# A change to a kernel

A Trainium2 kernel in raw Bass. Each change is traced through the code before it is run; then its result is given, and at the end why.

## The inputs

From the reference program:

~~~python
kernel_name = 'mk_seq_preln_d2_jaxref_r8_9f4d85'
~~~

The reference program's inputs, by name, type and shape:

~~~text
L0_attn_hidden_states: float32 [1, 1024, 256]
L0_attn_Wq: float32 [256, 256]
L0_attn_Wk: float32 [256, 256]
L0_attn_Wv: float32 [256, 256]
L0_attn_Wo: float32 [256, 256]
L0_attn_gamma: float32 [16]
L0_attn_beta: float32 [16]
L0_ffn_router_weight: float32 [16, 256]
L0_ffn_e_bias: float32 [16]
L0_ffn_w_up: float32 [16, 256, 128]
L0_ffn_w_down: float32 [16, 128, 256]
L0_ffn_shared_up: float32 [256, 512]
L0_ffn_shared_down: float32 [512, 256]
L1_attn_wq_down: float32 [256, 192]
L1_attn_wq_nope: float32 [192, 2048]
L1_attn_wq_rope: float32 [192, 1024]
L1_attn_wkv_down: float32 [256, 64]
L1_attn_wv_up: float32 [64, 3072]
L1_attn_wk_nope: float32 [64, 2048]
L1_attn_wk_rope: float32 [64, 1024]
L1_attn_wo: float32 [3072, 256]
L1_ffn_gate_w: float32 [704, 256]
L1_ffn_up_w: float32 [704, 256]
L1_ffn_down_w: float32 [256, 704]
L1_ffn_gate_s: float32 [704]
L1_ffn_up_s: float32 [704]
L1_ffn_down_s: float32 [256]
~~~

## The kernel

This version passes the check below. Parts that the changes do not touch are left out, as marked.

~~~python
import numpy as np
import concourse.bass as bass
from concourse import mybir
from contextlib import ExitStack
F32 = mybir.dt.float32
F32R = mybir.dt.float32r
BF16 = mybir.dt.bfloat16
ALU = mybir.AluOpType
ACT = mybir.ActivationFunctionType
AX = mybir.AxisListType
P = 128
T = 1024
NT = T // P
D = 256
NC = D // P
EPS = 1e-5
H0, D0 = 16, 16
SLOTS = 8
NSH = 4
NR = 16
NE = NSH + NR
# ... lines 22 to 24 left out
DN, DR = 128, 64
QR, KVR = 192, 64
DV = DN + DR
SCALE = 1.0 / float(DN + DR) ** 0.5
# ... lines 29 to 32 left out
def build(nc, x, consts, wqkv, wo0, wr, up, down, wd, wqn, wkn, wqr, wkr, wv, wo1, rope, gu, gsus, dnw, ds, out,
          stop_after=99, dbg=None):
    ctx = ExitStack()
    with ctx:
# ... lines 37 to 41 left out
        X, XN, XTH, XTL = place(0, ("X", [P, NT, D], F32), ("XN", [P, NT, D], F32),
                                ("XTH", [P, NC, T], F32R), ("XTL", [P, NC, T], F32R))
        (IDF, IDB, MASKB, CST, STAT, MV, VE, RSTD, HALF, ROPE, WRR, WRH, WRL, RT, CMB, GSUS, DS) = place(
            32, ("IDF", [P, P], F32), ("IDB", [P, P], BF16), ("MASKB", [P, P], BF16), ("CST", [P, 208], F32),
            ("STAT", [P, NT, 6], F32), ("MV", [P, NT, 2], F32), ("VE", [P, 64], F32), ("RSTD", [P, 64], F32),
            ("HALF", [P, 64], F32), ("ROPE", [P, 2, NT, DR], F32), ("WRR", [P, NC, NR], F32),
            ("WRH", [P, NC, NR], F32R), ("WRL", [P, NC, NR], F32R), ("RT", [P, 8, P], F32),
            ("CMB", [P, NT, NE], F32), ("GSUS", [P, 2, NF], F32), ("DS", [P, D], F32))
        Y, SQ, WC, WS, BETAC, BH, BL, ONE = place(
            48, ("Y", [P, NT, 2, H0, D0], F32), ("SQ", [P, 2, 2 * H0, D0], F32), ("WC", [P, NC, 2 * D], F32),
            ("WS", [P, NC * 2 * H0 + 1], F32), ("BETAC", [1, 2, D0], F32), ("BH", [1, 2 * D], F32R),
# ... lines 53 to 56 left out
        SLT, VA = place(108, ("SLT", [P, 2, NT, H0, SLOTS, D0], BF16), ("VA", [P, NT, H0, D0 + 1], F32))
        VS, SD = place(181, ("VS", [P, NT, 2, H0], F32), ("SD", [P, NT, 2, H0], F32))
        AT, VR = place(181, ("AT", [P, 2, 2304], F32), ("VR", [P, 2, NT, D0 + 1], F32))
        (OT4,) = place(16, ("OT4", [P, H0 // 4, T], F32))
        STK = place(88, ("STK", [P, 2, 2, T], BF16))[0]
        (OT0,) = place(108, ("OT0", [P, NC, T], F32))
        UP, DOWN = place(48, ("UP", [P, NE, NC, MI], F32), ("DOWN", [P, NE, D], F32))
# ... lines 64 to 86 left out
        PS = ctx.enter_context(nc.psum_tensor("PS", [P, 8, 512], F32))
        made = {}
        def sem(name):
            if name not in made:
                made[name] = ctx.enter_context(nc.semaphore(name))
            return made[name]
        loads = {}
        def mm3(o, left, right, start=True, stop=True):
            (lh, ll), (rh, rl) = left, right
            nc.tensor.matmul(o, lh, rh, start=start, stop=False)
            nc.tensor.matmul(o, lh, rl, start=False, stop=False)
            return nc.tensor.matmul(o, ll, rh, start=False, stop=stop)
        def f(ap):
            return ap.bitcast(F32)
# ... lines 101 to 114 stand in the diff
                g = slice(2 * j, 2 * j + 2)
                nc.gpsimd.tensor_scalar(VE[:, g], MV[:, g, 1], 1.0, EPS, ALU.mult, ALU.add).then_inc(sem(f"ln{k}_ve"), 1)
                pool.wait_ge(sem(f"ln{k}_ve"), j + 1)
# ... lines 118 to 127 stand in the diff
            pe.wait_ge(sem(f"ln{k}_xn"), 2 * j + 2)
            if j >= 2:
                pe.wait_ge(sem(f"ln{k}_lo"), j - 1)
            bank = PS[:, banks[j % 2], :].rearrange("p (c t) -> p c t", c=NC)
            for i in range(2):
                for c in range(NC):
                    last = nc.tensor.transpose(bank[:, c, i * P:(i + 1) * P],
                                               XN[:, 2 * j + i, c * P:(c + 1) * P], IDF[:, :])
            last.then_inc(sem(f"ln{k}_tr"), 1)
        def ln_act(act, k, banks):
            for j in range(NT // 2):
# ... lines 139 to 151 stand in the diff
            pool.wait_ge(sem(name), value)
            pool.sem_inc(sem("pool_waited"), 1)
        def tile(tt):
            return slice(tt * P, (tt + 1) * P)
        def qk_bank(tt):
            return PS[:, 2 + tt % 6, :]
        BASE = [0, 1, 3, 6]
        NB = 4
        OPS, SPB = 4, (6, 7)
        LN_BANKS = (0, 1)
        def l0_scores(pe, h, p, g):
            for j in range(g + 1):
                n = BASE[g] + j
                if not (isinstance(h, int) and 10 * h + n < NB):
# ... lines 166 to 171 left out
        def l0_stack(pe, h, qk):
            if not (isinstance(h, int) and 2 * h + qk == 0):
                pe.wait_ge(sem("l0_stke"), 2 * h + qk)
            for tt in range(NT):
                last = nc.tensor.matmul(PS[:, SPB[tt // 4], (tt % 4) * P:(tt % 4 + 1) * P],
                                        SLT[:, qk, tt, bass.ds(h, 1), :, :].rearrange("p o s d -> p (o s d)"),
                                        IDB[:, :], start=True, stop=True)
            last.then_inc(sem("l0_stk"), 1)
        def l0_av(pe, h, p, g):
# ... lines 181 to 183 left out
            if not (isinstance(h, int) and h == 0 and g < 2):
                pe.wait_ge(sem("l0_oev"), 4 * h + g - 1)
            at = AT[:, g % 2, 0:2048].rearrange("p (s t) -> p s t", s=8)
            o = PS[0:D0 + 1, OPS + g % 2, 0:256]
# ... lines 188 to 222 left out
        def dve_stack_out(dve, h, p, qk):
            dve.wait_ge(sem("l0_stk"), 2 * h + qk + 1)
            if not (isinstance(h, int) and h < 2):
# ... lines 226 to 228 left out
        def dve_values(dve, h, p):
            if not (isinstance(h, int) and h < 2):
                dve.wait_ge(sem("l0_av"), 4 * (h - 1))
            nc.vector.tensor_copy(VR[:, p], VA[:, :, bass.ds(h, 1), :].rearrange("p t o e -> p t (o e)"))\
                .then_inc(sem("l0_vr"), 1)
        def dve_out(dve, h, r, g):
            dve.wait_ge(sem("l0_av"), 4 * h + g + 1)
            dst = OT4[32 * r:32 * r + D0 + 1, :, :].rearrange("p q t -> p (q t)")
            nc.vector.tensor_copy(dst[:, bass.ds((h - r) * (T // 4) + 256 * g, 256)], PS[0:D0 + 1, OPS + g % 2, 0:256])\
# ... lines 238 to 250 left out
        def loop_heads4(eng, one):
            one(0, 0, first=True)
            with eng.Fori(0, (H0 - 4) // 4) as i:
# ... lines 254 to 256 left out
            one(H0 - 3, 1)
            one(H0 - 2, 2)
            one(H0 - 1, 3, final=True)
        def loop_heads(eng, one):
            one(0, 0, first=True)
            with eng.Fori(0, H0 // 2 - 1) as i:
                one(2 * i + 1, 1)
                one(2 * i + 2, 0)
            one(H0 - 1, 1, final=True)
        def moe_split(pool, e, p):
            if not (isinstance(e, int) and e < 2):
                pool_wait(pool, "m_up", 2 * e - 2)
            src = UP[:, bass.ds(e, 1), :, :].rearrange("p o c i -> p (o c) i")
            nc.gpsimd.tensor_copy(UPH[:, p], src).then_inc(sem("m_hi"), 1)
            pool_wait(pool, "m_hi", 2 * e + 1)
            nc.gpsimd.tensor_tensor(UPL[:, p], src, f(UPH[:, p]), ALU.subtract).then_inc(sem("m_split"), 1)
            if not (isinstance(e, int) and e < 2):
                pool_wait(pool, "m_dn", 4 * e - 4)
            src = DOWN[:, bass.ds(e, 1), :].rearrange("p o d -> p (o d)")
            nc.gpsimd.tensor_copy(DNH[:, p], src).then_inc(sem("m_hi"), 1)
            pool_wait(pool, "m_hi", 2 * e + 2)
            nc.gpsimd.tensor_tensor(DNL[:, p], src, f(DNH[:, p]), ALU.subtract).then_inc(sem("m_dsplit"), 1)
        def moe_up(pe, e, p):
            pe.wait_ge(sem("m_split"), e + 1)
            for n in range(2):
                if not (isinstance(e, int) and e < 2):
                    pe.wait_ge(sem("m_relu"), 2 * (e - 2) + n + 1)
                for c in range(NC):
                    last = mm3(PS[:, 2 * p + n, :], (UPH[:, p, c, :], UPL[:, p, c, :]),
                               xt(c, slice(512 * n, 512 * n + 512)), start=(c == 0), stop=(c == NC - 1))
                last.then_inc(sem("m_up"), 1)
        def moe_down(pe, e, p):
            for b in range(4):
# ... lines 290 to 293 left out
                if not (isinstance(e, int) and e < 1):
                    pe.wait_ge(sem("m_acc"), 8 * (e - 1) + 2 * b + 2)
                for i in range(2):
                    last = mm3(PS[:, 4 + b, 256 * i:256 * i + 256], (AH[:, p, tile(2 * b + i)], AL[:, p, tile(2 * b + i)]),
                               (DNH[:, p, :], DNL[:, p, :]))
                last.then_inc(sem("m_dn"), 1)
        def moe_act(act, e, p):
            for n in range(2):
                act.wait_ge(sem("m_up"), 2 * e + n + 1)
                if not (isinstance(e, int) and e < 1):
                    act.wait_ge(sem("m_al"), 2 * e - 1 + n)
                nc.scalar.activation(RELU[:, n, :], PS[:, 2 * p + n, :], ACT.Relu).then_inc(sem("m_relu"), 1)
                act.wait_ge(sem("m_relu"), 2 * e + n + 1)
                if not (isinstance(e, int) and e < 2):
                    act.wait_ge(sem("m_dn"), 4 * e - 4)
                nc.scalar.activation(AH[:, p, 512 * n:512 * n + 512], RELU[:, n, :], ACT.Square).then_inc(sem("m_ah"), 1)
                act.wait_ge(sem("m_ah"), 2 * e + n + 1)
                nc.scalar.activation(RELU[:, n, :], RELU[:, n, :], ACT.Square).then_inc(sem("m_sq"), 1)
        def moe_lo(dve, e, p):
            for n in range(2):
# ... lines 314 to 330 stand in the diff
            pe.wait_ge(sem("ld_prod"), 64)
            for half in range(2):
                for m, (r0, r1) in enumerate(((0, P), (P, QR))):
                    bank = 2 * m + half
                    for i in range(8):
                        last = nc.tensor.matmul(PS[0:r1 - r0, bank, 64 * i:64 * i + 64], WQN[:, 8 * half + i, r0:r1],
                                                WKN[:, 8 * half + i, :], start=True, stop=True)
                last.then_inc(sem("p_wn"), 1)
            pe.wait_ge(sem("m_acc"), 8 * NE)
# ... lines 340 to 346 left out
        def l1_products_out(act):
            for half in range(2):
                act.wait_ge(sem("p_wn"), half + 1)
                cols = slice(H1 * DR + 512 * half, H1 * DR + 512 * half + 512)
                nc.scalar.copy(WRN[:, 0, cols], PS[:, half, :]).then_inc(sem("wn"), 1)
                nc.scalar.copy(WRN[0:QR - P, 1, cols], PS[0:QR - P, 2 + half, :]).then_inc(sem("wn"), 1)
# ... lines 353 to 356 left out
        LN2_BANKS = (6, 7)
        def l1_latents(pe):
# ... lines 359 to 361 left out
            for n in range(2):
                pe.wait_ge(sem("ln2_lo"), 2 * n + 2)
                for m in range(2):
                    for c in range(NC):
                        last = mm3(PS[:, 2 * m + n, :], (WDH[:, c, tile(m)], WDL[:, c, tile(m)]),
                                   xt(c, slice(512 * n, 512 * n + 512)), start=(c == 0), stop=(c == NC - 1))
                    last.then_inc(sem("lat"), 1)
            for tt in range(NT):
                for c in range(NC):
                    last = mm3(PS[:, 4, tt * KVR:(tt + 1) * KVR], xt(c, tile(tt)),
# ... lines 372 to 394 left out
        def l1_rotate(dve, tt):
            co = ROPE[:, 0, tt, :].unsqueeze(1).to_broadcast([P, H1, DR])
            h = DR // 2
            for name, banks, buf, ready in (("q_rot", (0, 2), TQ, 3 * tt + 1), ("k_rot", (4, 6), TK, 3 * tt + 3)):
# ... lines 399 to 401 left out
                src = PS[:, banks[0]:banks[1], :].rearrange("p b (h d) -> p (b h) d", d=DR)
                a, b = (buf[:, i, :].rearrange("p (h d) -> p h d", d=DR) for i in range(2))
                nc.vector.tensor_tensor(a, src, co, ALU.mult).then_inc(sem(name), 1)
                for j in range(2):
                    si = ROPE[:, 1, tt, j * h:(j + 1) * h].unsqueeze(1).to_broadcast([P, H1, h])
                    nc.vector.tensor_tensor(b[:, :, j * h:(j + 1) * h], src[:, :, (1 - j) * h:(2 - j) * h], si,
                                            ALU.mult).then_inc(sem(name), 1)
        def l1_sums(pool, tt):
# ... lines 410 to 414 left out
            for e, cols in ((0, slice(0, DR)), (1, slice(2 * P - DR, 2 * P))):
                nc.gpsimd.tensor_tensor(dst[:, :, cols], a[:, :, e], b[:, :, e], ALU.add).then_inc(sem("q_sum"), 1)
# ... lines 417 to 419 left out
            nc.gpsimd.tensor_tensor(KTOK[:, tt % 2, :], TK[:, 0, :], TK[:, 1, :], ALU.add).then_inc(sem("k_sum"), 1)
# ... lines 421 to 426 left out
        def l1_transpose(pe, tt):
            pe.wait_ge(sem("q_sum"), 2 * tt + 2)
            pe.wait_ge(sem("q_un"), tt + 1)
            for g in range(6):
# ... lines 431 to 436 left out
                for i in range(4):
                    col = (4 * (g % 4) + i) * P
                    last = nc.tensor.transpose(PS[:, 6 + g % 2, i * P:(i + 1) * P], src[:, tt % 2, col:col + P], IDF[:, :])
                last.then_inc(sem("q_tr" if g < 4 else "k_tr"), 1)
        def l1_transposed(act, tt):
            for g in range(6):
                act.wait_ge(sem("q_tr" if g < 4 else "k_tr"), 4 * tt + g + 1 if g < 4 else 2 * tt + g - 3)
                dst = (QT if g < 4 else KT)[:, 4 * (g % 4):4 * (g % 4) + 4, tile(tt)]
                nc.scalar.activation(dst, PS[:, 6 + g % 2, :].rearrange("p (h t) -> p h t", h=4), ACT.Copy,
                                     scale=SCALE if g < 4 else 1.0).then_inc(sem("qk_t"), 1)
# ... lines 447 to 455 left out
        def back(h, n, k, total):
            if n - k >= 0:
                return h, n - k
            return None if isinstance(h, int) and h == 0 else (h - 1, n - k + total)
# ... lines 460 to 490 left out
        def a_transpose(pe, h, i):
            pe.wait_ge(sem("a_p"), 8 * h + i + 1)
            tt, w = ORDER[i], p_view(i)
            for b in range(1 + tt // 4):
# ... lines 495 to 497 left out
                for sb in range(4 * b, min(tt + 1, 4 * b + 4)):
                    last = nc.tensor.transpose(PS[:, PT_BANKS + n % 2, tile(sb % 4)], w[:, tile(sb)], IDF[:, :])
# ... lines 500 to 529 left out
        def ring_rows(p):
            return slice(0, DR) if p == 0 else slice(DR, P)
        def key_rows(h, p):
            return KT[ring_rows(p), :, :].rearrange("p q t -> p (q t)")[:, bass.ds((h - p) * (T // 2), T)]
        def a_hi(act, h, p, what):
            if not (isinstance(h, int) and h < 2):
                act.wait_ge(sem("a_s"), 8 * (h - 1))
            if what == 0:
                nc.scalar.copy(QH[:, p, :], QT[:, bass.ds(h, 1), :].rearrange("p o t -> p (o t)"))\
# ... lines 539 to 543 left out
        def a_lo(pool, h, p):
            r = ring_rows(p)
            pool_wait(pool, "a_hi", 2 * h + 1)
            nc.gpsimd.tensor_tensor(QL[:, p, :], QT[:, bass.ds(h, 1), :].rearrange("p o t -> p (o t)"),
                                    f(QH[:, p, :]), ALU.subtract).then_inc(sem("a_lo"), 1)
            pool.wait_ge(sem("a_hi"), 2 * h + 2)
            pool_wait(pool, "a_lo", 2 * h + 1)
            nc.gpsimd.tensor_tensor(KL[r, p, :], key_rows(h, p), f(KH[r, p, :]), ALU.subtract).then_inc(sem("a_lo"), 1)
            pool_wait(pool, "a_lo", 2 * h + 2)
        def a_exp(act, h, i):
# ... lines 554 to 556 left out
            col = bass.ds(8 * h + ORDER[i], 1)
            nc.scalar.activation(p_view(i), s_view(i), ACT.Exp, bias=NM[:, col], accum_out=LS[:, col])\
# ... lines 559 to 566 left out
        def a_max(dve, h, i):
            dve.wait_ge(sem("a_s"), 8 * h + i + 1)
            nc.vector.tensor_reduce(NM[:, bass.ds(8 * h + ORDER[i], 1)], s_view(i), axis=AX.X, op=ALU.max, negate=True)\
                .then_inc(sem("a_m"), 1)
        def a_out(dve, h, i, p):
            dve.wait_ge(sem("a_o"), 8 * h + i + 1)
            c = ORDER[i] * P + p * KVR
            nc.vector.tensor_copy(QT[:, bass.ds(h - p, 1), c:c + KVR].rearrange("p o d -> p (o d)"),
# ... lines 575 to 582 left out
        def a_weights_sum(dve, h):
            dve.wait_ge(sem("a_p"), 8 * h + 8)
            nc.vector.reciprocal(RL[:, bass.ds(8 * h, NT)], LS[:, bass.ds(8 * h, NT)]).then_inc(sem("a_rl"), 1)
        def a_normalise(pool, h, p):
            pool_wait(pool, "a_rl", h + 1)
            pool_wait(pool, "a_n", 8 * h + 8)
            o = QT[:, bass.ds(h - p, 1), :].rearrange("p o (t d) -> p (o t) d", d=P)[:, :, p * KVR:(p + 1) * KVR]
            nc.gpsimd.tensor_tensor(o, o, RL[:, bass.ds(8 * h, NT)].unsqueeze(2).to_broadcast([P, NT, KVR]),
                                    ALU.mult).then_inc(sem("a_on"), 1)
        def o1_banks(tt):
            return (0, 1) if tt % 2 == 0 else (4, 5)
        def o1_transpose(pe, tt):
# ... lines 595 to 597 left out
            for q in range(H1 // 2):
                last = nc.tensor.transpose(PS[:, o1_banks(tt)[q // 4], tile(q % 4)],
                                           QT[:, 2 * q, tile(tt)], IDF[:, :])
                if q % 4 == 3:
                    last.then_inc(sem("o1_tr"), 1)
        def o1_project(pe, tt):
            pe.wait_ge(sem("o1_ta"), tt + 1)
            pe.wait_ge(sem("o1_td"), tt + 1)
            if tt >= 2:
                pe.wait_ge(sem("x3"), tt - 1)
# ... lines 608 to 619 left out
        LN3_BANKS = (6, 7)
        def ff_split(pool, k):
# ... lines 622 to 625 left out
            nc.gpsimd.tensor_tensor(GUL[:, k % 2], GU[:, k], f(GUH[:, k % 2]), ALU.subtract).then_inc(sem("ff_w"), 1)
        def ff_up(pe, k):
# ... lines 628 to 630 left out
            for j in range(2):
                for n in range(2):
                    if k == 0:
                        pe.wait_ge(sem("ln3_lo"), 2 * n + 2)
                    for c in range(NC):
                        last = mm3(PS[:, 4 * (k % 2) + 2 * j + n, :],
                                   (GUH[:, k % 2, NC * j + c, :], GUL[:, k % 2, NC * j + c, :]),
                                   xt(c, slice(512 * n, 512 * n + 512)), start=(c == 0), stop=(c == NC - 1))
# ... lines 639 to 641 left out
            return PS[:, b:b + 2, :].rearrange("p b n -> p (b n)")
        def ff_act(act, k):
            act.wait_ge(sem("ff_gu"), k + 1)
            if k >= 2:
                act.wait_ge(sem("ff_h"), k - 1)
            nc.scalar.activation(EX[:, k % 2, :], gu_banks(k, 0), ACT.Silu, scale=GSUS[:, 0, k:k + 1])\
                .then_inc(sem("ff_ex"), 1)
        def ff_gate(dve, k):
# ... lines 650 to 667 stand in the diff
            hi = RT[:, 4, 0:64].rearrange("p (g a) -> p g a", a=2)
            lo = RT[:, 4, 64:128].rearrange("p (g a) -> p g a", a=2)
            V.tensor_tensor(hi, s4[:, :, :, 0], s4[:, :, :, 1], ALU.max)
            step(V.tensor_tensor(lo, s4[:, :, :, 0], s4[:, :, :, 1], ALU.min))
            t1, t2, t3, gs = (RT[:, 5, 32 * k:32 * k + 32] for k in range(4))
            V.tensor_tensor(t1, hi[:, :, 0], hi[:, :, 1], ALU.max)
            V.tensor_tensor(t2, hi[:, :, 0], hi[:, :, 1], ALU.min)
            step(V.tensor_tensor(t3, lo[:, :, 0], lo[:, :, 1], ALU.max))
            step(V.tensor_tensor(t2, t2, t3, ALU.max))
            step(V.tensor_tensor(gs, t1, t2, ALU.add))
            g3 = gs.rearrange("p (t g) -> p t g", g=NGRP)
            other = g3.unsqueeze(2).to_broadcast([P, NT, NGRP, NGRP])
            own = g3.unsqueeze(3).to_broadcast([P, NT, NGRP, NGRP])
            gt = RT[:, 6, :].rearrange("p (t g o) -> p t g o", t=NT, g=NGRP)
            eq = RT[:, 7, :].rearrange("p (t g o) -> p t g o", t=NT, g=NGRP)
            V.tensor_tensor(gt, other, own, ALU.is_gt)
            step(V.tensor_tensor(eq, other, own, ALU.is_equal))
            tri = LTRI.unsqueeze(1).to_broadcast([P, NT, NR])
            step(V.tensor_tensor(RT[:, 7, :].rearrange("p (t e) -> p t e", t=NT),
                                 RT[:, 7, :].rearrange("p (t e) -> p t e", t=NT), tri, ALU.mult))
            step(V.tensor_tensor(RT[:, 6, :], RT[:, 6, :], RT[:, 7, :], ALU.add))
            step(V.reduce_sum(t1, RT[:, 6, :].rearrange("p (g o) -> p g o", o=NGRP), axis=AX.X))
            step(V.tensor_scalar(t1, t1, 1.5, None, ALU.is_lt))
            step(V.tensor_tensor(RT[:, 3, :].rearrange("p (g o) -> p g o", o=4),
                                 RT[:, 2, :].rearrange("p (g o) -> p g o", o=4),
                                 t1.unsqueeze(2).to_broadcast([P, 32, 4]), ALU.mult))
            key = KEY.unsqueeze(1).to_broadcast([P, NT, NR])
            m = RT[:, 4, 0:NT]
            sel = [r3(6), r3(7)]
            for n in range(2):
                step(V.reduce_max(m, ms, axis=AX.X))
                step(V.tensor_tensor(sel[n], ms, m.unsqueeze(2).to_broadcast([P, NT, NR]), ALU.is_equal))
                step(V.tensor_tensor(sel[n], sel[n], key, ALU.mult))
                step(V.reduce_max(m, sel[n], axis=AX.X))
                step(V.tensor_tensor(sel[n], sel[n], m.unsqueeze(2).to_broadcast([P, NT, NR]), ALU.is_equal))
                if n == 0:
                    step(V.scalar_tensor_tensor(out=ms, in0=sel[0], scalar=NEG, in1=ms, op0=ALU.mult, op1=ALU.add))
            step(V.tensor_tensor(sel[0], sel[0], sel[1], ALU.add))
            step(V.tensor_tensor(sc, sc, sel[0], ALU.mult))
            step(V.reduce_sum(m, sc, axis=AX.X))
            step(V.tensor_scalar(m, m, 1e-20, None, ALU.add))
            step(V.reciprocal(m, m))
            step(V.tensor_tensor(CMB[:, :, NSH:NE], sc, m.unsqueeze(2).to_broadcast([P, NT, NR]), ALU.mult))
        @block.sync
        def _(sp):
            def load(name, dst, src):
                sp.dma_start(dst, src).then_inc(sem("ld_" + name), 16)
            for j in range(2):
                load("x", X[:, 4 * j:4 * j + 4, :], x.rearrange("(t p) d -> p t d", p=P)[:, 4 * j:4 * j + 4, :])
# ... lines 717 to 721 left out
            load("ds", DS[:], ds)
# ... lines 723 to 726 left out
            sp.wait_ge(sem("x1"), NT)
# ... lines 728 to 737 left out
            for tt in range(NT):
                sp.wait_ge(sem("y"), tt + 1)
                sp.dma_start(out[tile(tt), :], XN[:, tt, :]).then_inc(sem("stored"), 16)
            sp.wait_ge(sem("stored"), 16 * NT)
        @block.gpsimd
        def _(pool):
            nc.gpsimd.memset(HALF[:], -0.5).then_inc(sem("half"), 1)
            nc.gpsimd.memset(IDF[:], 0.0).then_inc(sem("cst0"), 1)
            nc.gpsimd.memset(IDB[:], 0.0).then_inc(sem("cst0"), 1)
            nc.gpsimd.memset(MASKB[:], 0.0).then_inc(sem("cst0"), 1)
            nc.gpsimd.memset(VA[:, :, :, D0:D0 + 1], 1.0).then_inc(sem("ones"), 1)
            nc.gpsimd.memset(f(ONE[:]), 1.0).then_inc(sem("one"), 1)
            nc.gpsimd.memset(CMB[:, :, 0:NSH], 1.0).then_inc(sem("ones"), 1)
            pool.wait_ge(sem("cst0"), 3)
            for m in (IDF, IDB):
# ... lines 753 to 759 left out
            for g in range(4):
                pool.wait_ge(sem("l0_p1"), 2 * g + 2)
                for qk in range(2):
                    z = Y[:, 2 * g:2 * g + 2, qk]
                    nc.gpsimd.tensor_tensor(z, z, SLT[:, qk, 2 * g:2 * g + 2, :, 0, :], ALU.subtract)\
# ... lines 765 to 769 left out
            pool.wait_ge(sem("x1"), NT)
            moe_split(pool, 0, 0)
            moe_split(pool, 1, 1)
            with pool.Fori(1, NE // 2) as i:
                moe_split(pool, 2 * i, 0)
                moe_split(pool, 2 * i + 1, 1)
            pool.wait_ge(sem("m_dsplit"), NE)
# ... lines 777 to 795 left out
        def _(act):
# ... lines 797 to 801 left out
            nc.scalar.copy(BH[:], BETAC[:].unsqueeze(1).to_broadcast([1, H0, 2, D0])).then_inc(sem("beta_hi"), 1)
            act.wait_ge(sem("ld_wr"), 16)
            nc.scalar.copy(WRH[:], WRR[:]).then_inc(sem("wr_hi"), 1)
            ln_act(act, 0, LN_BANKS)
            for tt in range(NT):
# ... lines 807 to 809 left out
                nc.scalar.activation(SQ[:, tt % 2], qk_bank(tt).rearrange("p (n d) -> p n d", d=D0), ACT.Square)\
                    .then_inc(sem("l0_csq"), 1)
                nc.scalar.copy(VA[:, tt, :, 0:D0], PS[:, tt % 2, 0:D].rearrange("p (h d) -> p h d", h=H0))\
                    .then_inc(sem("l0_v"), 1)
                if tt % 2:
                    r = slice(tt - 1, tt + 1)
                    act.wait_ge(sem("l0_vs"), tt + 1)
                    nc.scalar.activation(SD[:, r, 0, :], VS[:, r, 0, :], ACT.Sqrt, scale=1.0).then_inc(sem("l0_sd"), 1)
                    nc.scalar.activation(SD[:, r, 1, :], VS[:, r, 1, :], ACT.Sqrt, scale=1.0 / D0)\
# ... lines 819 to 822 left out
                    nc.scalar.copy(SLT[:, qk, 2 * g:2 * g + 2, :, 0, :], Y[:, 2 * g:2 * g + 2, qk]).then_inc(sem("l0_p1"), 1)
            for g in range(4):
                act.wait_ge(sem("l0_r1"), 2 * g + 2)
                for qk, s in ((0, 1), (1, 3)):
                    nc.scalar.copy(SLT[:, qk, 2 * g:2 * g + 2, :, s, :], Y[:, 2 * g:2 * g + 2, qk]).then_inc(sem("l0_p2"), 1)
            loop_heads4(act, lambda h, r, first=False, **kw: act_head(act, h, r % 2, first))
            for j in range(4):
                act.wait_ge(sem("l0_ot"), j + 1)
                bank = PS[:, 6 + j % 2, :].rearrange("p (c t) -> p c t", c=NC)
# ... lines 832 to 838 stand in the diff
                moe_act(act, 2 * i, 0)
                moe_act(act, 2 * i + 1, 1)
            act.wait_ge(sem("ld_wd"), 16)
            nc.scalar.copy(WDH[:], WDR[:]).then_inc(sem("wd_hi"), 1)
            l1_products_out(act)
            ln_act(act, 2, LN2_BANKS)
            for n in range(2):
                act.wait_ge(sem("lat"), 2 * n + 1)
# ... lines 847 to 869 left out
            ln_act(act, 3, LN3_BANKS)
# ... lines 871 to 874 left out
        def _(dve):
            def x_loaded(tt):
# ... lines 877 to 880 left out
            wc = WC[:].rearrange("p c (n d) -> p c n d", d=D0)
            ws = WS[:, 0:NC * 2 * H0].rearrange("p (c n) -> p c n", c=NC)
            nc.vector.tensor_tensor(wc, WQR[:, :, 0:2 * D].rearrange("p c (n d) -> p c n d", d=D0),
                                    GAMMA.unsqueeze(1).unsqueeze(1).to_broadcast([P, NC, 2 * H0, D0]), ALU.mult)\
                .then_inc(sem("wc"), 1)
            nc.vector.reduce_sum(WS[0:1, NC * 2 * H0:NC * 2 * H0 + 1], BETA[0:1, :], axis=AX.X).then_inc(sem("betac"), 1)
            dve.wait_ge(sem("wc"), 1)
            nc.vector.reduce_sum(ws, wc, axis=AX.X).then_inc(sem("wc"), 1)
            dve.wait_ge(sem("betac"), 1)
            for q in range(2):
                nc.vector.scalar_tensor_tensor(
                    out=BETAC[:, q, :], in0=WS[0:1, NC * 2 * H0:NC * 2 * H0 + 1].to_broadcast([1, D0]),
                    scalar=-1.0 / D0, in1=BETA[0:1, :], op0=ALU.mult, op1=ALU.add).then_inc(sem("betac"), 1)
# ... lines 894 to 901 stand in the diff
                .then_inc(sem("wq_lo"), 1)
            dve.wait_ge(sem("beta_hi"), 1)
            nc.vector.tensor_tensor(BL[:].rearrange("p (h q d) -> p h q d", q=2, d=D0),
                                    BETAC[:].unsqueeze(1).to_broadcast([1, H0, 2, D0]),
                                    f(BH[:]).rearrange("p (h q d) -> p h q d", q=2, d=D0), ALU.subtract)\
# ... lines 907 to 913 stand in the diff
                    nc.vector.reduce_sum(VS[:, tt], SQ[:, tt % 2], axis=AX.X).then_inc(sem("l0_vr0"), 1)
                    dve.wait_ge(sem("l0_vr0"), tt + 1)
                    nc.vector.tensor_tensor(VS[:, tt], VS[:, tt], CST[:, 80:112].rearrange("p (q h) -> p q h", q=2),
                                            ALU.add).then_inc(sem("l0_vs"), 1)
                r = slice(2 * j, 2 * j + 2)
                dve.wait_ge(sem("l0_sd"), 2 * j + 2)
                nc.vector.reciprocal(SD[:, r], SD[:, r]).then_inc(sem("l0_rs"), 1)
                dve.wait_ge(sem("l0_rs"), j + 1)
                for tt in (2 * j, 2 * j + 1):
                    nc.vector.tensor_tensor(Y[:, tt].rearrange("p q h d -> p (q h) d"),
                                            qk_bank(tt).rearrange("p (n d) -> p n d", d=D0),
                                            SD[:, tt].rearrange("p q h -> p (q h)").unsqueeze(2)
                                            .to_broadcast([P, 2 * H0, D0]), ALU.mult).then_inc(sem("l0_z"), 1)
            for g in range(4):
                r = slice(2 * g, 2 * g + 2)
                dve.wait_ge(sem("l0_p2"), 2 * g + 2)
                nc.vector.tensor_tensor(SLT[:, 0, r, :, 2, :], Y[:, r, 0], SLT[:, 0, r, :, 1, :], ALU.subtract)\
                    .then_inc(sem("l0_p3"), 1)
                nc.vector.tensor_tensor(SLT[:, 1, r, :, 6, :], Y[:, r, 1], SLT[:, 1, r, :, 3, :], ALU.subtract)\
# ... lines 933 to 936 left out
                nc.vector.tensor_copy(th(k[:, :, :, 1:3]), th(k[:, :, :, 0:1]).to_broadcast([P, 32, 2, D0]))
                nc.vector.tensor_copy(th(k[:, :, :, 4:6]), th(k[:, :, :, 3:4]).to_broadcast([P, 32, 2, D0]))
                nc.vector.tensor_copy(th(q[:, :, :, 6:8]), th(q[:, :, :, 0:2]))
                dve.wait_ge(sem("l0_p3"), 2 * g + 2)
                nc.vector.tensor_copy(th(k[:, :, :, 7:8]), th(k[:, :, :, 6:7]))
                nc.vector.tensor_copy(th(q[:, :, :, 3:6]), th(q[:, :, :, 0:3])).then_inc(sem("l0_slots"), 1)
            dve_stack_out(dve, 0, 0, 0)
            dve_stack_out(dve, 0, 0, 1)
# ... lines 945 to 982 stand in the diff
            dve.wait_ge(sem("ld_rope"), 16)
            for tt in range(NT):
                l1_rotate(dve, tt)
            dve.wait_ge(sem("k_hi"), 1)
            nc.vector.tensor_tensor(KL[P - KVR:P, 0, :], LT[P - KVR:P, 1, :], f(KH[P - KVR:P, 0, :]), ALU.subtract)\
                .then_inc(sem("k_lo"), 1)
            dve.wait_ge(sem("k_hi"), 2)
            nc.vector.tensor_tensor(KL[0:KVR, 1, :], PB[0:KVR, 0, :], f(KH[0:KVR, 1, :]), ALU.subtract)\
                .then_inc(sem("k_lo"), 1)
            def one(h, p, first=False, final=False):
                for i in range(NT):
                    dve_unit(dve, h, p, i)
                    if i == 2 and not first:
                        a_weights_sum(dve, h - 1)
            loop_heads(dve, one)
            for i in range(NT - 3, NT):
                a_group_out(dve, H1 - 1, i, 0)
                a_out(dve, H1 - 1, i - 1, 1)
# ... lines 1001 to 1014 stand in the diff
            for tt in range(NT):
                dve.wait_ge(sem("ff_y"), tt + 1)
                nc.vector.tensor_tensor(XN[:, tt], PS[:, tt, 0:D], DS[:], ALU.mult).then_inc(sem("y_ds"), 1)
                dve.wait_ge(sem("y_ds"), tt + 1)
                nc.vector.tensor_tensor(XN[:, tt], XN[:, tt], X[:, tt], ALU.add).then_inc(sem("y"), 1)
        @block.tensor
        def _(pe):
            pe.wait_ge(sem("ident"), 3)
            for j in range(4):
                ln_pe(pe, 0, LN_BANKS, j)
# ... lines 1025 to 1027 left out
            for tt in range(NT):
# ... lines 1029 to 1033 left out
                for c in range(NC):
                    mm3(qk_bank(tt), xt(c, tile(tt)), (WQH[:, c, 0:2 * D], WQL[:, c, 0:2 * D]), start=(c == 0),
# ... lines 1036 to 1039 left out
                for c in range(NC):
                    last = mm3(PS[:, tt % 2, 0:D], xt(c, tile(tt)), (WQH[:, c, 2 * D:], WQL[:, c, 2 * D:]),
# ... lines 1042 to 1050 left out
            l0_av(pe, H0 - 1, 1, 3)
            pe.wait_ge(sem("l0_oev"), 4 * H0)
            for tt in range(NT):
                if tt >= 4:
                    pe.wait_ge(sem("l0_on"), tt - 3)
                for q in range(H0 // 4):
                    last = nc.tensor.transpose(PS[:, tt % 4, q * P:(q + 1) * P], OT4[:, q, tile(tt)], IDF[:, :])
                last.then_inc(sem("l0_tok"), 1)
            for j in range(4):
                pe.wait_ge(sem("l0_on"), 2 * j + 2)
                if j >= 2:
                    pe.wait_ge(sem("l0_oT"), j - 1)
                bank = PS[:, 6 + j % 2, :].rearrange("p (c t) -> p c t", c=NC)
                for i in range(2):
                    for c in range(NC):
                        last = nc.tensor.transpose(bank[:, c, i * P:(i + 1) * P],
                                                   XN[:, 2 * j + i, c * P:(c + 1) * P], IDF[:, :])
                last.then_inc(sem("l0_ot"), 1)
            pe.wait_ge(sem("ld_wo0"), 16)
            for tt in range(NT):
                pe.wait_ge(sem("l0_oT"), tt // 2 + 1)
                if tt >= 2:
                    pe.wait_ge(sem("x1"), tt - 1)
                for c in range(NC):
# ... lines 1075 to 1098 stand in the diff
                if j == 0:
                    pe.wait_ge(sem("w2"), 4)
                ln_pe(pe, 2, LN2_BANKS, j)
            l1_latents(pe)
            pe.wait_ge(sem("ld_wrn"), 32)
            pe.wait_ge(sem("wn0"), 1)
            for tt in range(NT):
                l1_project(pe, tt)
                if tt:
# ... lines 1108 to 1113 left out
                    pe_unit(pe, h, p, i)
            loop_heads(pe, one)
            for i in range(NT - 3, NT):
                a_transpose(pe, H1 - 1, i)
                a_values(pe, H1 - 1, i - 1)
            a_values(pe, H1 - 1, NT - 1)
            pe.wait_ge(sem("a_on"), H1)
            o1_transpose(pe, 0)
            for tt in range(NT):
                if tt + 1 < NT:
                    o1_transpose(pe, tt + 1)
                o1_project(pe, tt)
            for j in range(4):
                ln_pe(pe, 3, LN3_BANKS, j)
            for k in range(NF):
                ff_up(pe, k)
            pe.wait_ge(sem("ff_h"), NF)
            pe.wait_ge(sem("ld_dnw"), 16)
            for tt in range(NT):
                for k in range(NF):
                    last = nc.tensor.matmul(PS[:, tt, 0:D], HT[:, k, tile(tt)], DNW[:, k, :],
                                            start=(k == 0), stop=(k == NF - 1))
                last.then_inc(sem("ff_y"), 1)
def rope_tables():
    inv = 1.0 / (np.float32(10000.0) ** (np.arange(0, DR, 2, dtype=np.float32) / np.float32(DR)))
# ... lines 1139 to 1142 left out
def layout(i):
# ... lines 1144 to 1150 left out
    cst[:, 80:96], cst[:, 96:112] = EPS * D0, EPS * D0
# ... lines 1152 to 1156 left out
    up = np.concatenate([i["L0_ffn_shared_up"].reshape(D, NSH, MI).transpose(1, 0, 2), i["L0_ffn_w_up"]], 0)
    a["up"] = up.reshape(NE, NC, P, MI).transpose(2, 0, 1, 3)
    down = np.concatenate([i["L0_ffn_shared_down"].reshape(NSH, MI, D), i["L0_ffn_w_down"]], 0)
# ... lines 1160 to 1187 left out
    a["ds"] = np.broadcast_to(i["L1_ffn_down_s"], (P, D))
# ... lines 1189 to 1202 left out
~~~

## The check

Each version is built for the chip and then run in the instruction-level simulator with its race detector on. The run must end, and the outputs must be finite and agree with the reference within bounds. A version can fail by a data race, a semaphore race, a deadlock, NaN or inf, wrong values, a read of memory that it has not written, or a refusal by the build. The simulator fills memory that was never written with NaN and refuses most reads of bytes that still belong to an earlier tile. The race detector takes semaphore waits and drains, with what follows from them, as order. Queue order serves between TensorE's matmuls and transposes, except in the row-tile case below; on another engine it does not order a compute instruction's write after an earlier compute instruction's read, whatever the distance. It also counts as data races, when nothing orders them, two engines on one PSUM bank and 32-partition quadrant, reads included; two matmuls from different row tiles of one tiling mode into one bank and quadrant; and two Pool instructions in which different Q7 cores both read or both write the same 16 partitions, the cores being counted from each operand's start partition. A wait on an engine's compute instruction covers its earlier compute instructions. Most reads of SBUF or PSUM bytes last written under another tensor's name are refused, padding included.

## Change 1, to the kernel above

~~~diff
--- before.py
+++ after.py
@@ -101,14 +101,13 @@
         GAMMA, BETA = CST[:, 0:16], CST[:, 16:32]
         EBIAS, KEY, LTRI = CST[:, 32:48], CST[:, 48:64], CST[:, 64:80]
         block = ctx.enter_context(nc.Block())
-        def ln_dve_stats(dve, k, x_ready):
-            for tt in range(NT):
+        def ln_dve_stats(dve, k, x_ready, j):
+            for tt in (2 * j, 2 * j + 1):
                 x_ready(tt)
                 nc.vector.bn_stats(STAT[:, tt, :], X[:, tt, :]).then_inc(sem(f"ln{k}_stat"), 1)
-                if tt % 2:
-                    for t2 in (tt - 1, tt):
-                        dve.wait_ge(sem(f"ln{k}_stat"), t2 + 1)
-                        nc.vector.bn_aggr(MV[:, t2, :], STAT[:, t2, :]).then_inc(sem(f"ln{k}_var"), 1)
+            for tt in (2 * j, 2 * j + 1):
+                dve.wait_ge(sem(f"ln{k}_stat"), tt + 1)
+                nc.vector.bn_aggr(MV[:, tt, :], STAT[:, tt, :]).then_inc(sem(f"ln{k}_var"), 1)
         def ln_pool(pool, k):
             for j in range(NT // 2):
                 pool.wait_ge(sem(f"ln{k}_var"), 2 * j + 2)
@@ -118,10 +117,9 @@
                 if k == 0 and j == 0:
                     pool.wait_ge(sem("half"), 1)
                 nc.gpsimd.tensor_tensor(RSTD[:, g], VE[:, g], HALF[:, g], ALU.pow).then_inc(sem(f"ln{k}_rstd"), 1)
-        def ln_dve_norm(dve, k):
-            for tt in range(NT):
-                if tt % 2 == 0:
-                    dve.wait_ge(sem(f"ln{k}_rstd"), tt // 2 + 1)
+        def ln_dve_norm(dve, k, j):
+            dve.wait_ge(sem(f"ln{k}_rstd"), j + 1)
+            for tt in (2 * j, 2 * j + 1):
                 nc.vector.tensor_scalar(XN[:, tt, :], X[:, tt, :], MV[:, tt, 0:1], RSTD[:, tt:tt + 1],
                                         ALU.subtract, ALU.mult).then_inc(sem(f"ln{k}_xn"), 1)
         def ln_pe(pe, k, banks, j):
@@ -139,13 +137,20 @@
                 act.wait_ge(sem(f"ln{k}_tr"), j + 1)
                 bank = PS[:, banks[j % 2], :].rearrange("p (c t) -> p c t", c=NC)
                 nc.scalar.copy(XTH[:, :, 256 * j:256 * j + 256], bank).then_inc(sem(f"ln{k}_hi"), 1)
-        def ln_dve_lo(dve, k, banks):
-            for j in range(NT // 2):
-                dve.wait_ge(sem(f"ln{k}_hi"), j + 1)
-                bank = PS[:, banks[j % 2], :].rearrange("p (c t) -> p c t", c=NC)
-                cols = slice(256 * j, 256 * j + 256)
-                nc.vector.tensor_tensor(XTL[:, :, cols], bank, f(XTH[:, :, cols]), ALU.subtract)\
-                    .then_inc(sem(f"ln{k}_lo"), 1)
+        def ln_dve_lo(dve, k, banks, j):
+            dve.wait_ge(sem(f"ln{k}_hi"), j + 1)
+            bank = PS[:, banks[j % 2], :].rearrange("p (c t) -> p c t", c=NC)
+            cols = slice(256 * j, 256 * j + 256)
+            nc.vector.tensor_tensor(XTL[:, :, cols], bank, f(XTH[:, :, cols]), ALU.subtract)\
+                .then_inc(sem(f"ln{k}_lo"), 1)
+        def ln_dve(dve, k, banks, x_ready):
+            for j in range(NT // 2 + 2):
+                if j < NT // 2:
+                    ln_dve_stats(dve, k, x_ready, j)
+                if 1 <= j <= NT // 2:
+                    ln_dve_norm(dve, k, j - 1)
+                if j >= 2:
+                    ln_dve_lo(dve, k, banks, j - 2)
         def xt(c, cols):
             return XTH[:, c, cols], XTL[:, c, cols]
         def pool_wait(pool, name, value):
@@ -314,17 +319,19 @@
                 dve.wait_ge(sem("m_sq"), 2 * e + n + 1)
                 nc.vector.tensor_tensor(AL[:, p, 512 * n:512 * n + 512], RELU[:, n, :],
                                         f(AH[:, p, 512 * n:512 * n + 512]), ALU.subtract).then_inc(sem("m_al"), 1)
+        def moe_acc_bank(dve, e, b):
+            dve.wait_ge(sem("m_dn"), 4 * e + b + 1)
+            for i in range(2):
+                tt = 2 * b + i
+                if not (isinstance(e, int) and e < 1):
+                    dve.wait_ge(sem("m_acc"), 8 * (e - 1) + tt + 1)
+                nc.vector.scalar_tensor_tensor(
+                    out=X[:, tt, :], in0=PS[:, 4 + b, 256 * i:256 * i + 256],
+                    scalar=CMB[:, tt, bass.ds(e, 1)], in1=X[:, tt, :], op0=ALU.mult, op1=ALU.add)\
+                    .then_inc(sem("m_acc"), 1)
         def moe_acc(dve, e):
             for b in range(4):
-                dve.wait_ge(sem("m_dn"), 4 * e + b + 1)
-                for i in range(2):
-                    tt = 2 * b + i
-                    if not (isinstance(e, int) and e < 1):
-                        dve.wait_ge(sem("m_acc"), 8 * (e - 1) + tt + 1)
-                    nc.vector.scalar_tensor_tensor(
-                        out=X[:, tt, :], in0=PS[:, 4 + b, 256 * i:256 * i + 256],
-                        scalar=CMB[:, tt, bass.ds(e, 1)], in1=X[:, tt, :], op0=ALU.mult, op1=ALU.add)\
-                        .then_inc(sem("m_acc"), 1)
+                moe_acc_bank(dve, e, b)
         def grab(bank, n, rows=slice(0, P)):
             return PS[rows, bank, 0:n]
         def l1_products(pe):
@@ -650,18 +657,20 @@
             dve.wait_ge(sem("ff_ex"), k + 1)
             nc.vector.scalar_tensor_tensor(out=HT[:, k, :], in0=gu_banks(k, 1), scalar=GSUS[:, 1, k:k + 1],
                                            in1=EX[:, k % 2, :], op0=ALU.mult, op1=ALU.mult).then_inc(sem("ff_h"), 1)
-        def router(dve):
+        def router(dve, between):
             count = [0]
             def step(ins):
                 count[0] += 1
                 ins.then_inc(sem("rt"), 1)
+                if count[0] in between:
+                    between[count[0]]()
                 dve.wait_ge(sem("rt"), count[0])
             def r3(i):
                 return RT[:, i, :].rearrange("p (t e) -> p t e", t=NT)
-            ex, sc, s, ms = r3(0), r3(1), r3(2), r3(3)
+            sc, s, ms = r3(1), r3(2), r3(3)
             V = nc.vector
-            dve.wait_ge(sem("rt_exp"), 1)
-            step(V.tensor_scalar(sc, ex, 1.0, None, ALU.add))
+            dve.wait_ge(sem("rt_tok"), 1)
+            step(V.tensor_scalar(RT[:, 1, :], PS[:, 6, 0:P], 1.0, None, ALU.add))
             step(V.reciprocal(sc, sc))
             step(V.tensor_tensor(s, sc, EBIAS.unsqueeze(1).to_broadcast([P, NT, NR]), ALU.add))
             s4 = RT[:, 2, :].rearrange("p (g a b) -> p g a b", a=2, b=2)
@@ -832,7 +841,8 @@
                 nc.scalar.copy(OT0[:, :, 256 * j:256 * j + 256], bank).then_inc(sem("l0_oT"), 1)
             ln_act(act, 1, LN_BANKS)
             act.wait_ge(sem("logits"), 1)
-            nc.scalar.activation(RT[:, 0, :], PS[:, 4, 0:P], ACT.Exp, scale=-1.0).then_inc(sem("rt_exp"), 1)
+            nc.scalar.activation(RT[0:NR].rearrange("p a b -> p (a b)"), PS[0:NR, 4:6, :].rearrange("p b n -> p (b n)"),
+                                 ACT.Exp, scale=-1.0).then_inc(sem("rt_exp"), 1)
             moe_act(act, 0, 0)
             moe_act(act, 1, 1)
             with act.Fori(1, NE // 2) as i:
@@ -894,8 +904,10 @@
             dve.wait_ge(sem("wc"), 2)
             nc.vector.scalar_tensor_tensor(out=wc, in0=ws.unsqueeze(3).to_broadcast([P, NC, 2 * H0, D0]),
                                            scalar=-1.0 / D0, in1=wc, op0=ALU.mult, op1=ALU.add).then_inc(sem("wc"), 1)
-            ln_dve_stats(dve, 0, x_loaded)
-            ln_dve_norm(dve, 0)
+            for j in range(NT // 2):
+                ln_dve_stats(dve, 0, x_loaded, j)
+            for j in range(NT // 2):
+                ln_dve_norm(dve, 0, j)
             dve.wait_ge(sem("wq_hi"), 2)
             nc.vector.tensor_tensor(WQL[:, :, 0:2 * D], WC[:], f(WQH[:, :, 0:2 * D]), ALU.subtract).then_inc(sem("wq_lo"), 1)
             nc.vector.tensor_tensor(WQL[:, :, 2 * D:], WQR[:, :, 2 * D:], f(WQH[:, :, 2 * D:]), ALU.subtract)\
@@ -907,7 +919,8 @@
                 .then_inc(sem("beta_lo"), 1)
             dve.wait_ge(sem("wr_hi"), 1)
             nc.vector.tensor_tensor(WRL[:], WRR[:], f(WRH[:]), ALU.subtract).then_inc(sem("wr_lo"), 1)
-            ln_dve_lo(dve, 0, LN_BANKS)
+            for j in range(NT // 2):
+                ln_dve_lo(dve, 0, LN_BANKS, j)
             for j in range(4):
                 for tt in (2 * j, 2 * j + 1):
                     dve.wait_ge(sem("l0_csq"), tt + 1)
@@ -945,38 +958,50 @@
             dve_values(dve, 0, 0)
             loop_heads4(dve, lambda h, r, **kw: dve_head(dve, h, r, **kw))
             dve_out(dve, H0 - 1, 3, 3)
-            for tt in range(NT):
-                dve.wait_ge(sem("l0_tok"), tt + 1)
-                o = PS[:, tt % 4, :].rearrange("p (h e) -> p h e", h=H0)
-                z = RT[:, tt, 0:H0]
-                nc.vector.tensor_scalar(z, o[:, :, D0], EPS, None, ALU.add).then_inc(sem("l0_z1"), 1)
-                dve.wait_ge(sem("l0_z1"), tt + 1)
+            for b in range(2):
+                dve.wait_ge(sem("l0_tok"), 4 * b + 4)
+                o = PS[:, 0:4, :].rearrange("p b (h e) -> p b h e", h=H0)
+                z = RT[:, 4 * b:4 * b + 4, 0:H0]
+                nc.vector.tensor_scalar(z, o[:, :, :, D0], EPS, None, ALU.add).then_inc(sem("l0_z1"), 1)
+                dve.wait_ge(sem("l0_z1"), b + 1)
                 nc.vector.reciprocal(z, z).then_inc(sem("l0_z2"), 1)
-                dve.wait_ge(sem("l0_z2"), tt + 1)
-                nc.vector.tensor_tensor(XN[:, tt].rearrange("p (h d) -> p h d", h=H0), o[:, :, 0:D0],
-                                        z.unsqueeze(2).to_broadcast([P, H0, D0]), ALU.mult).then_inc(sem("l0_on"), 1)
-            for tt in range(NT):
+                dve.wait_ge(sem("l0_z2"), b + 1)
+                for i in range(4):
+                    nc.vector.tensor_tensor(XN[:, 4 * b + i].rearrange("p (h d) -> p h d", h=H0), o[:, i, :, 0:D0],
+                                            z[:, i].unsqueeze(2).to_broadcast([P, H0, D0]), ALU.mult)\
+                        .then_inc(sem("l0_on"), 1)
+            def x1(tt):
                 dve.wait_ge(sem("l0_wo"), tt + 1)
                 nc.vector.tensor_tensor(X[:, tt], PS[:, 4 + tt % 2, 0:D], X[:, tt], ALU.add).then_inc(sem("x1"), 1)
-            ln_dve_stats(dve, 1, lambda tt: dve.wait_ge(sem("x1"), tt + 1))
-            ln_dve_norm(dve, 1)
-            ln_dve_lo(dve, 1, LN_BANKS)
-            moe_lo(dve, 0, 0)
-            moe_lo(dve, 1, 1)
-            router(dve)
+                dve.wait_ge(sem("x1"), tt + 1)
+            ln_dve(dve, 1, LN_BANKS, x1)
+            between = {1: lambda: moe_lo(dve, 0, 0), 5: lambda: moe_lo(dve, 1, 1), 13: lambda: moe_lo(dve, 2, 0),
+                       21: lambda: moe_lo(dve, 3, 1)}
+            for e in range(NSH - 1):
+                for b in range(4):
+                    between[8 * e + 8 + b] = lambda e=e, b=b: moe_acc_bank(dve, e, b)
+            router(dve, between)
             dve.wait_ge(sem("ones"), 2)
-            moe_acc(dve, 0)
-            with dve.Fori(1, NE // 2) as i:
+            def experts(i):
                 moe_lo(dve, 2 * i, 0)
                 moe_acc(dve, 2 * i - 1)
                 moe_lo(dve, 2 * i + 1, 1)
                 moe_acc(dve, 2 * i)
-            moe_acc(dve, NE - 1)
-            ln_dve_stats(dve, 2, lambda tt: dve.wait_ge(sem("m_acc"), 8 * NE - NT + tt + 1))
-            ln_dve_norm(dve, 2)
+            experts(NSH // 2)
+            with dve.Fori(NSH // 2 + 1, NE // 2) as i:
+                experts(i)
             dve.wait_ge(sem("wd_hi"), 1)
             nc.vector.tensor_tensor(WDL[:], WDR[:], f(WDH[:]), ALU.subtract).then_inc(sem("wd_lo"), 1)
-            ln_dve_lo(dve, 2, LN2_BANKS)
+            def x2(tt):
+                if tt % 2 == 0:
+                    moe_acc_bank(dve, NE - 1, tt // 2)
+                dve.wait_ge(sem("m_acc"), 8 * NE - NT + tt + 1)
+            for j in range(NT // 2):
+                ln_dve_stats(dve, 2, x2, j)
+            for j in range(NT // 2):
+                ln_dve_norm(dve, 2, j)
+            for j in range(NT // 2):
+                ln_dve_lo(dve, 2, LN2_BANKS, j)
             for n in range(2):
                 dve.wait_ge(sem("lat"), 2 * n + 2)
                 nc.vector.tensor_copy(LT[:, 1, 512 * n:512 * n + 512], PS[:, 2 + n, :]).then_inc(sem("lt"), 1)
@@ -1001,14 +1026,13 @@
             a_out(dve, H1 - 1, NT - 1, 1)
             a_weights_sum(dve, H1 - 1)
             o1_out(dve, 0, 1)
-            for tt in range(NT):
+            def x3(tt):
                 if tt + 1 < NT:
                     o1_out(dve, tt + 1, 1)
                 dve.wait_ge(sem("o1"), tt + 1)
                 nc.vector.tensor_tensor(X[:, tt], PS[:, 2 + tt % 2, 0:D], X[:, tt], ALU.add).then_inc(sem("x3"), 1)
-            ln_dve_stats(dve, 3, lambda tt: dve.wait_ge(sem("x3"), tt + 1))
-            ln_dve_norm(dve, 3)
-            ln_dve_lo(dve, 3, LN3_BANKS)
+                dve.wait_ge(sem("x3"), tt + 1)
+            ln_dve(dve, 3, LN3_BANKS, x3)
             dve.wait_ge(sem("ld_ds"), 16)
             for k in range(NF):
                 ff_gate(dve, k)
@@ -1075,24 +1099,35 @@
                     last = nc.tensor.matmul(PS[:, 4 + tt % 2, 0:D], OT0[:, c, tile(tt)], WO0[:, c, :],
                                             start=(c == 0), stop=(c == NC - 1))
                 last.then_inc(sem("l0_wo"), 1)
-            for j in range(4):
-                ln_pe(pe, 1, LN_BANKS, j)
+                if tt in (5, 7):
+                    ln_pe(pe, 1, LN_BANKS, (tt - 5) // 2)
+            ln_pe(pe, 1, LN_BANKS, 2)
+            ln_pe(pe, 1, LN_BANKS, 3)
             pe.wait_ge(sem("wr_lo"), 1)
-            for tt in range(NT):
-                pe.wait_ge(sem("ln1_lo"), tt // 2 + 1)
+            pe.wait_ge(sem("x1"), NT)
+            for n in range(2):
+                pe.wait_ge(sem("ln1_lo"), 2 * n + 2)
                 for c in range(NC):
-                    last = mm3(PS[:, 4, tt * NR:(tt + 1) * NR], xt(c, tile(tt)), (WRH[:, c, :], WRL[:, c, :]),
+                    last = mm3(PS[0:NR, 4 + n, :], (WRH[:, c, :], WRL[:, c, :]), xt(c, slice(512 * n, 512 * n + 512)),
                                start=(c == 0), stop=(c == NC - 1))
             last.then_inc(sem("logits"), 1)
             moe_up(pe, 0, 0)
+            pe.wait_ge(sem("rt_exp"), 1)
+            for tt in range(NT):
+                last = nc.tensor.transpose(PS[:, 6, tt * NR:(tt + 1) * NR], RT[0:NR, tt, :], IDF[0:NR, 0:NR])
+            last.then_inc(sem("rt_tok"), 1)
             moe_up(pe, 1, 1)
-            pe.wait_ge(sem("rt_exp"), 1)
+            pe.wait_ge(sem("rt"), 1)
             moe_down(pe, 0, 0)
-            with pe.Fori(1, NE // 2) as i:
+            def experts(i):
                 moe_up(pe, 2 * i, 0)
                 moe_down(pe, 2 * i - 1, 1)
                 moe_up(pe, 2 * i + 1, 1)
                 moe_down(pe, 2 * i, 0)
+            experts(1)
+            experts(NSH // 2)
+            with pe.Fori(NSH // 2 + 1, NE // 2) as i:
+                experts(i)
             moe_down(pe, NE - 1, 1)
             l1_products(pe)
             for j in range(4):
~~~

### Trace

1. The hunks in the diff's order.
 - a) `ln_dve_stats` and `ln_dve_norm` take a pair index `j`. They touch STAT, MV, XN and `ln{k}_stat/var/rstd/xn`.
 - b) `ln_dve_lo` takes `j`. A new `ln_dve` pipelines stats(j), norm(j-1) and lo(j-2).
 - c) `moe_acc_bank` is split out of `moe_acc`: X, CMB, PSUM banks 4 to 7, `m_acc`.
 - d) `router` gets `between` callbacks and reads bank 6 after `rt_tok`.
 - e) ACT's exp covers `RT[0:NR]` from banks 4 and 5, 16 rows.
 - f) Layer 0 LN on DVE becomes three loops over j.
 - g) The attention normalisation runs in two batches of four banks. `x1`, `between`, `experts` and `x2` are new.
 - h) `x3` goes into `ln_dve(dve, 3, ...)`.
 - i) PE gets ln1 transposes at tt 5 and 7, transposed logits, transposes into bank 6 with `rt_tok`, and a Fori from 3.

2. Hunks a, b and f, k = 0. All stats, then all norms, then all lo, as before. The bn_aggr for tt still waits on `stat` tt+1. Norm j reads MV and RSTD after `rstd` j+1, which Pool raises after `var` 2j+2. This closes.

3. Batched normalisation. For b=0, DVE waits `l0_tok` 4 and reads banks 0 to 3. PE tt=4 waits `l0_on` 1 and rewrites bank 0. Can it clash with the reads for i=1..3? Those read banks 1 to 3, and the z read of bank 0 is finished before `l0_z1` is met. PE tt=7 waits `l0_on` 4, so `l0_tok` 8 follows and b=1 runs. RT rows 4 to 7 are written and waited through `l0_z1`/`l0_z2` at 2. No fault.

4. `ln_dve` for k=1, traced against PE. The order on DVE is:
 - j=0: x1(0), x1(1).
 - j=1: x1(2), x1(3), norm(0), giving `ln1_xn` 2.
 - j=2: x1(4), x1(5), norm(1), lo(0), which waits `ln1_hi` 1.

 That `hi` needs ln_pe(1, ..., 0). PE issues it at `if tt in (5, 7)` after wo for tt=5, and wo 5 needs `x1` 4. This is met without x1(6). lo(1) at j=3 comes after x1(7). It needs ln_pe 1 after tt=7, which needs `x1` 6 and `xn` 4. lo(2) and lo(3) need ln_pe 2 and 3, with `xn` 6 and 8 and `lo` 1 and 2. There is no cycle. Bank 0 was last read for `l0_on`, already waited at 8. XTH overlies OT4, but the OT4 reads precede on PE and `tr` covers them.

5. Logits. `PS[0:NR, 4 + n, :]` is [16, 512], one bank each. Stationary is [128, 16], moving is [128, 512]. PE waits `x1` NT, so DVE's reads of banks 4 and 5 are done. ACT reads 2 x 512 = 1024 columns into RT's 8 x 128 columns on 16 rows. PE waits `rt_exp` 1, then transposes eight [16, 128] blocks into bank 6, columns 16·tt. Bank 6 was last read by ACT for `l0_oT`, waited at 4. DVE step 1 waits `rt_tok` 1, and PE waits `rt` 1 before moe_down(0) writes banks 4 to 7. RT's PE readers finish before DVE rewrites RT, again through `rt_tok`. This closes.

6. `between` numbering. Router steps: 1 add, 2 reciprocal, 3 bias, 4 lo, 5 t3, 6 t2, 7 gs, 8 eq, 9 and 10, 11 sum, 12 is_lt, 13 mask, 14 to 19 for n=0, 20 to 24 for n=1, 25 to 30 the tail. Keys are 1, 5, 8-11, 13, 16-19, 21 and 24-27; all are at most 30 and none repeats. DVE order is lo0, lo1, acc0, lo2, acc1, lo3, acc2, then experts(2): lo4, acc3, lo5, acc4. That matches PE's down0, up2, down1, up3, down2, up4, down3. PE and DVE both run i=1 and 2 unrolled, then Fori 3 to 9.

7. Does acc0 read CMB before `ones` is waited? The two `ones` memsets precede Pool's ln rstd instructions, and DVE has waited those; a wait on a later Pool instruction covers them. CMB columns from NSH on are used only by e≥4, after step 30. X is written by acc0 after norm read it: the `ln1_hi` waits follow `xn` through PE, so this is ordered.

8. `x2` for k=2. x2(0), (2), (4) and (6) call moe_acc_bank(19, 0..3). PE's moe_down(19) needs `m_acc` from e=18, already issued by the loop. All stats precede norm and lo, and PE runs `l1_products`, waiting `m_acc` 8·NE, before ln_pe(2). DVE raises those 160 before any lo(2). WDL moved ahead of the last acc; it waits `wd_hi` from ACT, which follows moe_act(19). That needs `m_al`, raised by lo 19 in the loop. Closes.

9. `ln_dve` for k=3 against PE. PE's printed lines are the o1 loop (`o1_transpose(pe, tt + 1)`, `o1_project(pe, tt)` for tt=0..7) and only after it `for j in range(4): ln_pe(pe, 3, LN3_BANKS, j)`. The diff does not touch these. Unlike k=1, nothing is interleaved. DVE's order is:
 - before: `o1_out(dve, 0, 1)`.
 - j=0: x3(0) calls o1_out(1); x3(1) calls o1_out(2).
 - j=1: o1_out(3), o1_out(4), norm(0).
 - j=2: x3(4) calls o1_out(5); x3(5) calls o1_out(6); norm(1); then lo(0) with `dve.wait_ge(sem("ln3_hi"), 1)`.

 o1_out(7) lies in x3(6), at j=3, behind that wait.

10. Can `ln3_hi` reach 1? ACT's `ln_act(act, 3, ...)` waits `ln3_tr` 1, raised by ln_pe(3, ..., 0), so PE must first finish o1_project(7). That one waits `o1_ta` 8, `o1_td` 8 and `x3` 6. `x3` is 6 after x3(5), so that part is met. `o1_td` 8 needs the eighth DVE copy. The body of `o1_out` is left out; DVE calls it once per tt, and `o1_td` beside `o1_ta` pairs with DVE's and ACT's halves of `o1_transpose`'s banks. After six x3 calls, DVE has issued o1_out 0 to 6, so `o1_td` is 7. PE stops at project 7, DVE at lo(0), ACT at `ln3_tr`. The cycle is closed, on any timing. Before the change all eight x3 steps preceded the first lo, so PE could finish.

11. Weighing: the earlier hunks trace clean, including layer 1's pipelining, where PE was rearranged to suit. The third LN got the DVE pipelining without PE's matching rearrangement. The circular wait between DVE's lo(0) and PE's o1_project(7) does not depend on schedule; its one unseen link is the increment in `o1_out`. The forecast is a hang in the second layer's output projection, after correct work up to there.

Verdict before the run: it deadlocks (chance of passing: 4 in 100).

### Result

The version deadlocked.

~~~text
DeadlockException: Deadlock detected!
simulate(): machine quiescent with 22 timeline(s) still parked — deadlock:
  core 0 I-1718: parked on SemWait { wait: SyncWait { sync_type: semaphore, id: 214, ant_name: Some("ln3_tr"), wait_mode: sem_ge_imm, wait_value: Some(1), wait_reg: None }, receive_overhead_ns: 8 }
  core 0 I-3445: parked on SemWait { wait: SyncWait { sync_type: semaphore, id: 215, ant_name: Some("ln3_hi"), wait_mode: sem_ge_imm, wait_value: Some(1), wait_reg: None }, receive_overhead_ns: 7 }
  core 0 I-625: parked on SemWait { wait: SyncWait { sync_type: semaphore, id: 159, ant_name: Some("ln3_var"), wait_mode: sem_ge_imm, wait_value: Some(8), wait_reg: None }, receive_overhead_ns: 35 }
[cut]
~~~

## Trying a fix

Steps 9 and 10 found this fault. The printed waits for `ln3_tr` 1 and `ln3_hi` 1 fit ACT and DVE; PE's line is likely in the cut. DVE's lo(0) must follow x3(7); delaying it alone leaves PE and ACT order, and `XTH` reuse, untouched.

~~~diff
--- before.py
+++ after.py
@@ -144,12 +144,12 @@
             nc.vector.tensor_tensor(XTL[:, :, cols], bank, f(XTH[:, :, cols]), ALU.subtract)\
                 .then_inc(sem(f"ln{k}_lo"), 1)
-        def ln_dve(dve, k, banks, x_ready):
-            for j in range(NT // 2 + 2):
+        def ln_dve(dve, k, banks, x_ready, lag=2):
+            for j in range(NT // 2 + lag):
                 if j < NT // 2:
                     ln_dve_stats(dve, k, x_ready, j)
                 if 1 <= j <= NT // 2:
                     ln_dve_norm(dve, k, j - 1)
-                if j >= 2:
-                    ln_dve_lo(dve, k, banks, j - 2)
+                if j >= lag:
+                    ln_dve_lo(dve, k, banks, j - lag)
         def xt(c, cols):
             return XTH[:, c, cols], XTL[:, c, cols]
@@ -1033,5 +1033,5 @@
                 nc.vector.tensor_tensor(X[:, tt], PS[:, 2 + tt % 2, 0:D], X[:, tt], ALU.add).then_inc(sem("x3"), 1)
                 dve.wait_ge(sem("x3"), tt + 1)
-            ln_dve(dve, 3, LN3_BANKS, x3)
+            ln_dve(dve, 3, LN3_BANKS, x3, lag=3)
             dve.wait_ge(sem("ld_ds"), 16)
             for k in range(NF):
~~~

With `lag=3`, lo(0) comes at j=3 after x3(6), x3(7) and norm(2). Project 7 can finish, then `ln3_tr` and `ln3_hi` rise. lo(1), lo(2) and lo(3) follow at j=4 to 6, meeting the bank-reuse waits. Layer 1 keeps lag 2. The remaining risk is that the early norms write `XN` while a left-out buffer there is live, or a race that the deadlock hid. Both seem unlikely. Chance of passing: 87 in 100.

The patched version passed the check.

The pass confirms that moving lo(0) past x3(6) removes the circular wait; the check reported nothing for the try's `XN` risk, and the patched version was not run on a chip. The try's count of what must come first rests on the left-out body of `o1_out`. The patch cures the fault; lo(0), the only lo that stood ahead of any `x3` step, now follows all of them, while the norms stay interleaved. "must follow x3(7)" is false: with PE's order kept, x3(6) suffices, since it calls `o1_out(7)`. "Layer 1 keeps lag 2" means the LN with `k=1`, which stands in layer 0. Interleaving the PE loop as for `k=1` is another possible mend; it would rest on left-out lines of PE, ACT and the memory layout.

## Why change 1 failed

The deciding rule comes from the code: on one engine, a wait must not stand ahead of that engine's own work that its signal needs. Before the change, the whole `x3` loop, with every `o1_out` call, stood ahead of `ln_dve_lo(dve, 3, LN3_BANKS)`, and that order protected these lines. The waits belong to the program, so a chip would hang too (not run).

The trace in hindsight. The forecast was right, and for the real cause; steps 9 and 10 decided it. Pool's printed wait for `ln3_var` 8 fits as well: `ln_pool` had passed its wait for 6, so stats(2) was done, and stats(3) stands behind lo(0).

Step 8 has one false statement. Of ACT's last moe_act it says "That needs `m_al`, raised by lo 19". `moe_act(19)` waits `2 * e - 1 + n`, that is `m_al` 37 and 38, and lo 18 raises those; lo 19 raises 39 and 40. Its conclusion stands. Step 11 names two LNs wrongly: "layer 1's pipelining" is that of `k=1`, in layer 0, and "the third LN" is `k=3`, the fourth counted from one.

Step 10 rested on the left-out body of `o1_out` for the `o1_td` increment, and said so. The failing run left PE's stopping point likely; the patched version, which delays lo on DVE and leaves PE's order alone, passed and bears it out. No second fault showed.

To carry over. When one engine's loops are pipelined so that a consumer wait moves ahead of later producer steps, list for each partner engine what it must finish before raising that signal, and check that none of it needs a step that now stands behind the wait. Repeat this at every call site, since here PE's order was rearranged for `k=1` and not for `k=3`.
